# A change to a kernel

A Trainium2 kernel in Tile. Each change is traced through the code before it is run; then its result is given, and at the end why.

## The inputs

The reference program's inputs, by name, type and shape:

~~~text
x: float32 [16, 192, 64, 64]
L0_conv_ln1_w: float32 [192]
L0_conv_ln1_b: float32 [192]
L0_conv_in_proj_w: float32 [384, 192]
L0_conv_in_proj_b: float32 [384]
L0_conv_dw_k: float32 [192, 1, 3, 3]
L0_conv_le_k: float32 [192, 1, 3, 3]
L0_conv_decay_logits: float32 [4, 192]
L0_conv_mix_logits: float32 [4, 192]
L0_conv_input_scale: float32 [4, 192]
L0_conv_bn_w: float32 [192]
L0_conv_bn_b: float32 [192]
L0_conv_out_proj_w: float32 [192, 192]
L0_conv_out_proj_b: float32 [192]
L0_conv_ln2_w: float32 [192]
L0_conv_ln2_b: float32 [192]
L0_conv_fc1_w: float32 [768, 192]
L0_conv_fc1_b: float32 [768]
L0_conv_fc2_w: float32 [192, 768]
L0_conv_fc2_b: float32 [192]
L1_conv_w1: float32 [48, 192]
L1_conv_gamma: float32 [48]
L1_conv_beta: float32 [48]
L1_conv_running_mean: float32 [48]
L1_conv_running_var: float32 [48]
L1_conv_w2: float32 [1728, 48]
L1_conv_b2: float32 [1728]
L1_conv_bias: float32 [192]
~~~

## The kernel

This version passes the check below.

~~~python
from contextlib import ExitStack
import concourse.bass as bass
import concourse.tile as tile
from concourse import mybir
from concourse.masks import make_identity
from concourse._compat import with_exitstack
F32 = mybir.dt.float32
AF = mybir.ActivationFunctionType
ALU = mybir.AluOpType
AX = mybir.AxisListType
PSUM = bass.MemoryType.PSUM
C = 192
HW = 64
NPIX = HW * HW
RW = HW + 2
CH = 512
CR = CH // HW
NCH = NPIX // CH
GR = 2 * CR
NG = HW // GR
NFC = 6
RED = 48
NTAP = 4
GC = 8
NCG = C // GC
BR = 16
NB = HW // BR
AR = CR // 2
PARTS = ((1, 6), (6, 12), (12, 18), (18, NCG))
(LN1W, LN1B, INB, GTB, DW, LE, DEC, MIX, ISC, BNW, BNB, OUTB, LN2W, LN2B, FC2B, BIAS, B2) = (
    0, 1, 2, 3, 4, 13, 22, 26, 30, 34, 35, 36, 37, 38, 39, 40, 41)
NPRM = 50
@with_exitstack
def conv_block_kernel(ctx: ExitStack, tc: tile.TileContext, x, prm, w_in, w_out, w_fc1, b_fc1, w_fc2, w1, bn1, w2, out):
    nc = tc.nc
    n_img_all = x.shape[0]
    n_pairs = n_img_all // 2
    n_half = n_img_all // 2
    xv = x.rearrange("b c h w -> b c (h w)")
    ov = out.rearrange("b c h w -> b c (h w)")
    HALF = (slice(0, 64), slice(64, 128))
    ORDER = {mybir.EngineType.PE, mybir.EngineType.DVE, mybir.EngineType.Activation, mybir.EngineType.SP,
             mybir.EngineType.Pool}
    def stt(o, in0, scalar, in1, **kw):
        nc.vector.scalar_tensor_tensor(o, in0, scalar, in1, ALU.mult, ALU.add, **kw)
    def load_cls3(dst, src):
        v = src.rearrange("(t p) n -> p t n", p=64)
        nc.sync.dma_start(dst[0:64], v)
        nc.sync.dma_start(dst[64:128], v)
    cp = ctx.enter_context(tc.tile_pool(name="const", bufs=1))
    dram = ctx.enter_context(tc.tile_pool(name="dram", bufs=1, space=bass.MemoryType.DRAM))
    GE = 2 * GC * BR
    pg_d = [dram.tile([n_half, NB, 2 * HW, (hi - lo) * GE], F32, tag=f"pg_d{i}", name=f"pg_d{i}")
            for i, (lo, hi) in enumerate(PARTS)]
    mixed_d = dram.tile([n_half, NB, 2 * HW, NCG, GC * BR], F32, tag="mixed_d", name="mixed_d")
    dv_d = dram.tile([NCG, 3, 128, GC], F32, tag="dv_d", name="dv_d")
    lv_d = dram.tile([NCG, 2, 5, 128, GC // 2], F32, tag="lv_d", name="lv_d")
    pt3 = cp.tile([128, 3, NPRM], F32, tag="pt3", name="pt3")
    eps5 = cp.tile([128, 1], F32, tag="eps5", name="eps5")
    eps6 = cp.tile([128, 1], F32, tag="eps6", name="eps6")
    k2 = ctx.enter_context(tc.tile_pool(name="k2", bufs=1))
    wo = k2.tile([128, C], F32, tag="wo", name="wo")
    wo2 = k2.tile([128, 3, 128], F32, tag="wo2", name="wo2")
    wf1 = k2.tile([128, 3, NFC * 128], F32, tag="wf1", name="wf1")
    wf2 = k2.tile([128, NFC, C], F32, tag="wf2", name="wf2")
    bf1 = k2.tile([128, NFC], F32, tag="bf1", name="bf1")
    w1t = k2.tile([128, 3, RED], F32, tag="w1t", name="w1t")
    w2t = k2.tile([RED, NTAP, C], F32, tag="w2t", name="w2t")
    b1 = k2.tile([RED, 4], F32, tag="b1", name="b1")
    s1 = k2.tile([RED, 1], F32, tag="s1", name="s1")
    pv = k2.tile([128, 2, NPRM], F32, tag="pv", name="pv")
    mean_bd = k2.tile([128, 128], F32, tag="mean_bd", name="mean_bd")
    def load_weights(k):
        if k == 0:
            for q in HALF:
                nc.gpsimd.memset(mean_bd[q, q], 1.0 / C)
            nc.sync.dma_start(wo, w_out[0:128])
            for q in HALF:
                nc.sync.dma_start(wo2[q, :, q], w_out[128:C].rearrange("k (t m) -> k t m", m=64))
        elif k == 1:
            load_cls3(wf1, w_fc1)
        elif k == 2:
            nc.sync.dma_start(wf2, w_fc2.rearrange("(m p) c -> p m c", p=128))
        elif k == 3:
            nc.sync.dma_start(bf1, b_fc1)
            load_cls3(w1t, w1)
            nc.sync.dma_start(w2t, w2[:, 0:NTAP, :])
        else:
            nc.sync.dma_start(b1, bn1)
            nc.sync.dma_start(pv[:, 0], prm[0:128])
            for q in HALF:
                nc.sync.dma_start(pv[q, 1], prm[128:C])
    def finish_weights(k, pb):
        if k == 0:
            nc.scalar.activation(s1, b1[:, 3:4], AF.Sqrt, bias=eps5[0:RED])
            nc.vector.reciprocal(s1, s1)
            nc.vector.tensor_mul(s1, s1, b1[:, 0:1])
            for m in range(NFC):
                for t in range(3):
                    nc.tensor.matmul(pb[:, m:m + 1], wf1[0:64, t, 128 * m:128 * m + 128],
                                     pt3[0:64, t, LN2B:LN2B + 1], start=(t == 0), stop=(t == 2))
            nc.vector.tensor_add(bf1, bf1, pb[:, 0:NFC])
        else:
            nc.vector.tensor_scalar_mul(wf1[:, k - 1], wf1[:, k - 1], pt3[:, k - 1, LN2W:LN2W + 1])
    n_blk = n_half * NB
    NPG = n_blk * GE
    lowp = ctx.enter_context(tc.tile_pool(name="low", bufs=1))
    low = lowp.tile([128, NPG + 5 * HW * (GC // 2)], F32, tag="low", name="low")
    pg_even = low[:, 0:NPG].rearrange("p (n k c j) -> p n k c j", k=2, c=GC, j=BR)
    lm_even = low[:, NPG:].rearrange("p (k m c) -> p k m c", k=5, m=HW)
    tiles3 = lambda a: a.rearrange("p (t n) -> p t n", t=3)
    y_low = low[:, 0:6 * CH].rearrange("p (t w e) -> p t w e", t=3, w=2)
    x2s = [tiles3(low[:, (6 + 3 * i) * CH:(9 + 3 * i) * CH]) for i in range(2)]
    mxs = [tiles3(low[:, (12 + 3 * i) * CH:(15 + 3 * i) * CH]) for i in range(2)]
    early = ExitStack()
    ce = early.enter_context(tc.tile_pool(name="early", bufs=1))
    ident = ce.tile([128, 128], F32, tag="ident", name="ident")
    ones = ce.tile([128, 128], F32, tag="ones", name="ones")
    bias_g = ce.tile([128, C], F32, tag="bias_g", name="bias_g")
    dec_b = ce.tile([128, 2, C // 2], F32, tag="dec_b", name="dec_b")
    bias_q = ce.tile([128, 3, C // 2], F32, tag="bias_q", name="bias_q")
    stats = ce.tile([128, C, 6], F32, tag="stats", name="stats")
    mask = ce.tile([128, 2, 1, HW], F32, tag="mask", name="mask")
    dev = ce.tile([128, 2, C], F32, tag="dev", name="dev")
    mats = [{"dm": ce.tile([128, 3, HW, GC], F32, tag=f"dm{i}", name=f"dm{i}")} for i in range(2)]
    mats[0]["lm"] = lm_even
    bn_sc = cp.tile([128, 2], F32, tag="bn_sc", name="bn_sc")
    bn_bi = cp.tile([128, 2], F32, tag="bn_bi", name="bn_bi")
    mv = cp.tile([128, 2, 2], F32, tag="mv", name="mv")
    def load_dm(g):
        for i, q in enumerate(HALF):
            v = dv_d[g, :, 0:1, :]
            src = bass.AP(v.tensor, v.offset, [[GC, HW], [128 * GC, 3], [1, HW * GC]])
            (nc.sync, nc.gpsimd)[i].dma_start(mats[g % 2]["dm"][q].rearrange("p k m c -> p k (m c)"), src)
    def load_lm(g):
        n = GC // 2
        for i, q in enumerate(HALF):
            v = lv_d[g, i, :, 0:1, :]
            src = bass.AP(v.tensor, v.offset, [[n, HW], [128 * n, 5], [1, HW * n]])
            (nc.sync, nc.gpsimd)[i].dma_start(mats[g % 2]["lm"][q].rearrange("p k m c -> p k (m c)"), src)
    def load_x2(n):
        p, c = divmod(n, NCH)
        lo, hi = c * CH, (c + 1) * CH
        for i, q in enumerate(HALF):
            nc.sync.dma_start(x2s[n % 2][q], xv[2 * p + i, :, lo:hi].rearrange("(t p) n -> p t n", p=64))
    def load_y(n, y, queue, ts=(0, 1, 2)):
        p, c = divmod(n, NCH)
        for t, q, i, c0 in ((0, slice(0, 128), 0, 0), (1, slice(0, 128), 1, 0), (2, HALF[0], 0, 128), (2, HALF[1], 1, 128)):
            if t in ts:
                nq = (q.stop - q.start) // 32
                ih, i8 = divmod(2 * p + i, n_half)
                v = mixed_d[i8, c // 2, HALF[ih]].rearrange("w g e -> w (g e)")[:, c0 * BR:(c0 + 32 * nq) * BR]
                for wh in range(2):
                    queue.dma_start(y[q, t, wh], v[32 * wh:32 * wh + 32].rearrange("w (q e) -> q w e", q=nq))
    with ExitStack() as stage:
        ka = stage.enter_context(tc.tile_pool(name="ka", bufs=1))
        wi = ka.tile([128, 3, NCG, 2, GC], F32, tag="wi", name="wi")
        lo = slice(0, 64)
        w0 = wf2.rearrange("p m c -> p (m c)").rearrange("p (t n) -> p t n", t=3)
        room = wf1.rearrange("p t m -> p (t m)")
        cut = lambda p, at_, n: room[0:p, at_:at_ + n]
        dg = cut(64, 768, 576).rearrange("p (t k n) -> p t k n", t=3, k=3)
        lnb = cut(64, 1344, 384).rearrange("p (t n) -> p t n", t=3)
        mean_w = cut(64, 0, 128)
        dcol, imp = cut(64, 1728, 64), cut(64, 1792, 64)
        indt, svt = cut(3, 1984, 128), cut(3, 2112, C)
        dec = ka.tile([64, 3, 4], F32, tag="dec", name="dec")
        gain = ka.tile([64, 3, 4], F32, tag="gain", name="gain")
        tmp = ka.tile([64, 3, 4], F32, tag="tmp", name="tmp")
        red = ka.tile([64, 3], F32, tag="red", name="red")
        bp = ka.tile([64, 3], F32, tag="bp", name="bp")
        sv = ka.tile([64, 3, 3, 3], F32, tag="sv", name="sv")
        ind = ka.tile([128, 3], F32, tag="ind", name="ind")
        gts = {}
        def bank():
            return psa.tile([128, CH], F32, tag="pb", name="pb")
        def projection_weights():
            by_group = lambda v: v.rearrange("p (k g c) -> p g k c", k=2, c=GC)
            flat = lambda v: v.rearrange("p g k c -> p (g k c)")
            for t in range(3):
                nc.vector.tensor_scalar_mul(wi[:, t], by_group(w0[:, t]), pt3[:, t, LN1W:LN1W + 1])
            pc = bank()
            for t in range(3):
                nc.tensor.matmul(pc[:, 0:2 * C], mean_w, flat(wi[lo, t]), start=(t == 0), stop=(t == 2))
            return lambda: [nc.vector.tensor_sub(flat(wi[:, t]), flat(wi[:, t]), pc[:, 0:2 * C]) for t in range(3)]
        def decays():
            nc.scalar.activation(dec, pt3[lo, :, DEC:DEC + 4], AF.Sigmoid)
            nc.vector.tensor_scalar(dec, dec, 0.05, 0.995, ALU.max, ALU.min)
            nc.scalar.activation(tmp, pt3[lo, :, ISC:ISC + 4], AF.Tanh)
            nc.vector.tensor_scalar_add(tmp, tmp, 1.0)
            nc.vector.tensor_reduce(red, pt3[lo, :, MIX:MIX + 4], AX.X, ALU.max)
            for t in range(3):
                nc.vector.tensor_scalar(gain[:, t], pt3[lo, t, MIX:MIX + 4], red[:, t:t + 1], None, ALU.subtract)
            nc.scalar.activation(gain, gain, AF.Exp)
        def gains():
            nc.vector.tensor_reduce(red, gain, AX.X, ALU.add)
            nc.vector.reciprocal(red, red)
            nc.vector.tensor_mul(gain, gain, tmp)
            nc.vector.tensor_scalar(tmp, dec, -1.0, 1.0, ALU.mult, ALU.add)
            nc.vector.tensor_mul(gain, gain, tmp)
            for t in range(3):
                nc.vector.tensor_scalar_mul(gain[:, t], gain[:, t], red[:, t:t + 1])
        def diagonals(t):
            for k, v in enumerate((pt3[lo, t, GTB:GTB + 1], dec[:, t, 2:3], dec[:, t, 3:4])):
                nc.vector.tensor_scalar_mul(dg[:, t, k], ident[lo, lo], v)
            nc.vector.tensor_scalar_mul(lnb[:, t], ones[lo], pt3[lo, t, LN1B:LN1B + 1])
        def gate_bias():
            pb = bank()
            for t in range(3):
                nc.tensor.matmul(pb[:, 0:C], lnb[:, t], w0[lo, t, C:2 * C], start=(t == 0), stop=False)
            for t in range(3):
                nc.tensor.matmul(pb[:, 64 * t:64 * t + 64], ones[lo], dg[:, t, 0], start=False, stop=(t == 2))
            nc.vector.tensor_copy(bias_g, pb[:, 0:C])
        def by_half(dst, src):
            for i, q in enumerate(HALF):
                nc.vector.tensor_copy(dst[q].rearrange("p (g c) -> p g c", c=GC // 2),
                                      src[q].rearrange("p (g i c) -> p g i c", i=2, c=GC // 2)[:, :, i])
        def decay_rows():
            pd = bank()[:, 0:2 * C].rearrange("p (k c) -> p k c", k=2)
            for t in range(3):
                for k in range(2):
                    nc.tensor.matmul(pd[:, k, 64 * t:64 * t + 64], ones[lo], dg[:, t, 1 + k],
                                     start=(t == 0 and k == 0), stop=(t == 2 and k == 1))
            for k in range(2):
                by_half(dec_b[:, k], pd[:, k])
        def projection_bias():
            pbp = bank()
            for t in range(3):
                for u in range(3):
                    nc.tensor.matmul(pbp[lo, t:t + 1], w0[lo, u, 64 * t:64 * t + 64], pt3[lo, u, LN1B:LN1B + 1],
                                     start=(u == 0), stop=(u == 2))
            nc.vector.tensor_add(bp, pbp[lo, 0:3], pt3[lo, :, INB])
            nc.vector.memset(ind, 1.0)
            nc.vector.tensor_add(ind[:, 1:2], ident[:, 63:64], ident[:, 127:128])
            nc.vector.tensor_add(ind[:, 2:3], ident[:, 0:1], ident[:, 64:65])
        def tap_sums(t):
            taps9 = pt3[lo, t, DW:DW + 9].rearrange("p (i j) -> p j i", j=3)
            for k, rr in enumerate((slice(0, 3), slice(1, 3), slice(0, 2))):
                nc.vector.tensor_reduce(sv[:, t, k, 1:3], taps9[:, 0::2, rr], AX.X, ALU.add)
                nc.vector.tensor_reduce(sv[:, t, k, 0:1], taps9[:, 1:2, rr], AX.X, ALU.add)
                nc.vector.tensor_add(sv[:, t, k, 0:1], sv[:, t, k, 0:1], sv[:, t, k, 1:2])
                nc.vector.tensor_add(sv[:, t, k, 0:1], sv[:, t, k, 0:1], sv[:, t, k, 2:3])
            nc.vector.tensor_scalar_mul(sv[:, t], sv[:, t], bp[:, t:t + 1])
            nc.vector.tensor_scalar_mul(sv[:, t, :, 1:3], sv[:, t, :, 1:3], -1.0)
        def columns():
            pi = bank()
            nc.tensor.transpose(pi[0:3, 0:128], ind, ident)
            nc.vector.tensor_copy(indt, pi[0:3, 0:128])
        def sums_across(k):
            pr = bank()
            for t in range(3):
                nc.tensor.transpose(pr[0:3, 64 * t:64 * t + 64], sv[:, t, k], ident[lo, lo])
            nc.vector.tensor_copy(svt, pr[0:3, 0:C])
        def conv_bias(k):
            pq = bank()
            nc.tensor.matmul(pq[:, 0:C], indt, svt, start=True, stop=True)
            by_half(bias_q[:, k], pq[:, 0:C])
        slot = lambda k: cut(64, 384 * (k % 2), 384).rearrange("p (t n) -> p t n", t=3)
        def vector(k):
            gv = slot(k)
            nc.vector.memset(gv, 0.0)
            if k < 3:
                nc.vector.tensor_copy(gv[:, :, 62:65], pt3[lo, :, DW + 3 * k:DW + 3 * k + 3])
            elif k < 6:
                le = pt3[lo, :, LE + 3 * (k - 3):LE + 3 * (k - 3) + 3]
                nc.vector.tensor_copy(gv[:, :, 62:65], le[:, :, ::-1])
            else:
                nc.vector.tensor_copy(gv[:, :, 63:64], gain[:, :, k - 4:k - 3])
        def runs(t):
            gv = slot(4)
            if t == 0:
                nc.vector.memset(imp, 0.0)
            for k, vec in ((0, gv[:, t, 63:127]), (1, gv[:, t, 63::-1])):
                run = cut(64, 1856 + 64 * k, 64)
                nc.vector.tensor_scalar_mul(dcol, ones[lo, 0:64], dec[:, t, k:k + 1])
                nc.vector.tensor_copy(imp[:, 0:1], gain[:, t, k:k + 1])
                nc.vector.tensor_tensor_scan(run, dcol, imp, 0.0, ALU.mult, ALU.add)
                nc.vector.tensor_add(vec, vec, run)
        def positions(k):
            pg = bank()
            for t in range(3):
                nc.tensor.transpose(pg[:, 64 * t:64 * t + 64], slot(k)[:, t], ident[lo, lo])
            gts[k] = ka.tile([128, C], F32, tag="gt", name="gt", bufs=2)
            nc.scalar.copy(gts[k], pg[:, 0:C])
        def store_vector(k, part):
            queue = (nc.sync, nc.gpsimd)[part % 2]
            if k < 3:
                n = NCG // 2
                queue.dma_start(dv_d[part * n:part * n + n, k].rearrange("g s c -> s g c"),
                                  gts[k].rearrange("s (g c) -> s g c", c=GC)[:, part * n:part * n + n])
            else:
                n = NCG // 4
                queue.dma_start(lv_d[part * n:part * n + n, :, k - 3].rearrange("g i s c -> s (g i) c"),
                                  gts[k].rearrange("s (g c) -> s g c", c=GC // 2)[:, 2 * part * n:2 * part * n + 2 * n])
        side = {}
        def beside(n, f, *args):
            side.setdefault(n, []).append((f, args))
        beside(0, decays)
        beside(1, gains)
        for t in range(3):
            beside(2 + t, diagonals, t)
        beside(5, gate_bias)
        beside(6, decay_rows)
        beside(7, projection_bias)
        for t in range(3):
            beside(8 + t, tap_sums, t)
        beside(8, columns)
        for k in range(3):
            beside(11 + 2 * k, sums_across, k)
            beside(12 + 2 * k, conv_bias, k)
        for k, n in enumerate((9, 11, 13, 15, 19, 24, 28, 32)):
            beside(n, vector, k)
            if k == 4:
                for t in range(3):
                    beside(n + 1 + t, runs, t)
            end = n + (5 if k == 4 else 2)
            beside(end, positions, k)
            for part in range(2 if k < 3 else 4):
                beside(end + 1 + part, store_vector, k, part)
        for k in range(5):
            beside(40 + k, load_weights, k)
        beside(46, load_dm, 0)
        beside(47, load_lm, 0)
        beside(48, load_dm, 1)
        beside(50, lambda: finish_weights(0, bank()))
        for k in range(3):
            beside(51 + k, finish_weights, k + 1, None)
        xp = stage.enter_context(tc.tile_pool(name="xa", bufs=4))
        sp = stage.enter_context(tc.tile_pool(name="sa", bufs=2))
        stg = stage.enter_context(tc.tile_pool(name="stg", bufs=2))
        psa = stage.enter_context(tc.tile_pool(name="psa", bufs=1, space=PSUM))
        n_ac = n_pairs * NCH
        per = BR // AR
        xr = x.rearrange("b (t p) (j u r) w -> b u p t j (r w)", p=64, u=2, r=2)
        ast = [dict() for _ in range(n_ac)]
        stag = {}
        def load_a(n):
            blk, part = divmod(n, per)
            p, u = divmod(blk, 2)
            xa = xp.tile([128, 3, CH], F32, tag="xa", name="xa")
            for i, q in enumerate(HALF):
                for t in range(3):
                    (nc.sync, nc.gpsimd)[i].dma_start(
                        xa[q, t].rearrange("p (g n) -> p g n", n=128), xr[2 * p + i, u, :, t, part * AR:(part + 1) * AR])
            ast[n]["xa"] = xa
        def pixels(n, t, g):
            return ast[n]["xa"][:, t, g * 128:(g + 1) * 128]
        def turn(n):
            xt = psa.tile([128, 3, AR, 128], F32, tag="xt", name="ps_xt")
            for t in range(3):
                for g in range(AR):
                    nc.tensor.transpose(xt[:, t, g], pixels(n, t, g), ident)
            ast[n].update(xt=xt, st6=sp.tile([128, AR, 2, 6], F32, tag="st6", name="st6"),
                          mv=sp.tile([128, AR, 2, 2], F32, tag="mva", name="mva"))
        def variance(n, g):
            s = ast[n]
            for i, q in enumerate(HALF):
                nc.vector.bn_stats(s["st6"][:, g, i], s["xt"][:, :, g, q])
                nc.vector.bn_aggr(s["mv"][:, g, i], s["st6"][:, g, i])
        def deviation(n):
            rs = sp.tile([128, AR, 2], F32, tag="rsa", name="rsa")
            nc.scalar.activation(rs, ast[n]["mv"][:, :, :, 1], AF.Sqrt, bias=eps6)
            nc.vector.reciprocal(rs, rs)
            ast[n]["rs"] = rs
        def project(n):
            blk, part = divmod(n, per)
            if part == 0:
                both_i = stg.tile([128, 2, 2 * C, BR], F32, tag="stg", name="stg")
                stag[blk] = [both_i[:, i] for i in range(2)]
            for g in range(AR):
                ps = [psa.tile([128, 2 * C], F32, tag=f"pj{i}", name=f"ps_pj{i}", bufs=2) for i in range(2)]
                for t in range(3):
                    for i, q in enumerate(HALF):
                        nc.tensor.matmul(ps[i], pixels(n, t, g)[q], wi[q, t].rearrange("p g k c -> p (g k c)"),
                                         start=(t == 0), stop=(t == 2))
                if n + 1 < n_ac:
                    variance(n + 1, g)
                j, rs = part * AR + g, ast[n]["rs"]
                nc.vector.tensor_scalar_mul(stag[blk][0][:, :, j], ps[0], rs[:, g, 0:1])
                nc.scalar.activation(stag[blk][1][:, :, j], ps[1], AF.Copy, scale=rs[:, g, 1:2])
        def each(blk):
            p, u = divmod(blk, 2)
            for i in range(2):
                ih, i8 = divmod(2 * p + i, n_half)
                for par, q in enumerate(HALF):
                    yield i, par, q, i8, 2 * u + par, HALF[ih]
        def store_first(blk):
            for i, par, q, i8, b, qh in each(blk):
                (nc.gpsimd, nc.sync)[par].dma_start(pg_even[qh, i8 * NB + b].rearrange("p k c j -> p (k c j)"),
                                                    stag[blk][i][q, 0:2 * GC].rearrange("p o j -> p (o j)"))
        def store(blk, d, queues):
            lo_, hi_ = PARTS[d]
            for i, par, q, i8, b, qh in each(blk):
                queues[par].dma_start(pg_d[d][i8, b, qh],
                                      stag[blk][i][q, lo_ * 2 * GC:hi_ * 2 * GC].rearrange("p o j -> p (o j)"))
        with tc.manual_schedule(engines=ORDER):
            for dst, src in ((pt3, prm), (w0, w_in)):
                v = src.rearrange("(t p) n -> p t n", p=64)
                nc.sync.dma_start(dst[HALF[0]], v)
                nc.scalar.dma_start(dst[HALF[1]], v)
            make_identity(nc, ident)
            nc.vector.memset(mean_w, 1.0 / C)
            nc.vector.memset(ones, 1.0)
            nc.vector.memset(eps6, 1e-6)
            nc.vector.memset(eps5, 1e-5)
            nc.vector.memset(mask, 1.0)
            for k, r in ((0, 0), (1, HW - 1)):
                nc.vector.memset(mask[:, k, :, r:r + 1], 0.0)
            nc.gpsimd.memset(mean_bd, 0.0)
            nc.gpsimd.memset(wo2, 0.0)
            for c in range(3):
                load_a(c)
            centre = projection_weights()
            turn(0)
            for g in range(AR):
                variance(0, g)
            centre()
            deviation(0)
            for n in range(n_ac):
                if n + 3 < n_ac:
                    load_a(n + 3)
                blk, part = divmod(n, per)
                if blk:
                    if part == 0:
                        store_first(blk - 1)
                    store(blk - 1, part, (nc.gpsimd, nc.sync))
                    if part == per - 1:
                        stag.pop(blk - 1)
                if n + 1 < n_ac:
                    turn(n + 1)
                project(n)
                if n + 1 < n_ac:
                    deviation(n + 1)
                for f, args in side.pop(n, ()):
                    f(*args)
            store_first(blk)
            store(blk, 0, (nc.gpsimd, nc.sync))
            for d in range(1, len(PARTS)):
                store(blk, d, (nc.gpsimd, nc.gpsimd))
    with ExitStack() as stage:
        pg_odd = []
        kb = stage.enter_context(tc.tile_pool(name="kb", bufs=1))
        pg_odd.append(kb.tile([128, n_blk, 2, GC, BR], F32, tag="pg_o0", name="pg_o0"))
        wb = stage.enter_context(tc.tile_pool(name="wb", bufs=2))
        kc = stage.enter_context(tc.tile_pool(name="kc", bufs=1))
        psb = stage.enter_context(tc.tile_pool(name="psb", bufs=2, space=PSUM))
        n_bp = C // 2
        hp_ = GC // 2
        grp = [dict() for _ in range(NCG)]
        bst = [dict() for _ in range(n_bp)]
        def load_pg(g):
            s = grp[g]
            if g == 2:
                pg_odd.append(kc.tile([128, n_blk, 2, GC, BR], F32, tag="pg_o1", name="pg_o1"))
            s["pg"] = pg_even if g % 3 == 0 else pg_odd[g % 3 - 1]
            if g:
                d = [lo_ <= g < hi_ for lo_, hi_ in PARTS].index(True)
                lo_ = (g - PARTS[d][0]) * GE
                nc.sync.dma_start(s["pg"].rearrange("p n k c j -> p n (k c j)"),
                                  pg_d[d][:, :, :, lo_:lo_ + GE].rearrange("i b p e -> p (i b) e"))
        def depthwise(k):
            g, c = divmod(k, hp_)
            s = grp[g]
            ps = psb.tile([128, 2, CH], F32, tag="d", name="ps_d", bufs=2)
            def part(di, src, dst, stop=False):
                for ih, q in enumerate(HALF):
                    for i, o in enumerate(HALF):
                        ch = c + hp_ * i
                        nc.tensor.matmul(dst(ps[o, ih]), mats[g % 2]["dm"][q, di + 1, :, ch], src(s["pg"][q, :, 0, ch]),
                                         start=(di == 0), stop=stop)
            blocks = lambda a: a.rearrange("p (i b) j -> p i b j", b=NB)
            rows4 = lambda a: a.rearrange("p (i j b) -> p i b j", b=NB, j=BR)
            part(0, blocks, rows4)
            part(-1, lambda a: blocks(a)[:, :, 0:NB - 1], lambda a: rows4(a)[:, :, 1:NB])
            part(-1, lambda a: blocks(a)[:, :, NB - 1, 0:BR - 1], lambda a: rows4(a)[:, :, 0, 1:BR])
            part(1, lambda a: blocks(a)[:, :, 1:NB], lambda a: rows4(a)[:, :, 0:NB - 1])
            part(1, lambda a: blocks(a)[:, :, 0, 1:BR], lambda a: rows4(a)[:, :, NB - 1, 0:BR - 1], True)
            q = wb.tile([128, 2, CH], F32, tag="q", name="q", bufs=3)
            edge = lambda a, r: a.rearrange("p k (i h) -> p k i h", h=HW)[:, :, :, r]
            nc.scalar.activation(q, ps, AF.Identity, bias=bias_q[:, 0, k:k + 1])
            for e, r in ((1, 0), (2, HW - 1)):
                nc.scalar.activation(edge(q, r), edge(ps, r), AF.Identity, bias=bias_q[:, e, k:k + 1])
            bst[k]["q"] = q
        def tables(k):
            bst[k]["tab"] = []
            for d in range(2):
                tab = wb.tile([128, 2 * CH], F32, tag=f"tab{d}", name=f"tab{d}")
                nc.scalar.activation(tab.rearrange("p (n h) -> p n h", h=HW), mask[:, d].broadcast_to([128, n_img_all, HW]),
                                     AF.Copy, scale=dec_b[:, d, k:k + 1])
                bst[k]["tab"].append(tab)
        def scans(k):
            q = bst[k]["q"].rearrange("p i n -> p (i n)")
            bst[k]["v"] = []
            for d in range(2):
                tab = bst[k]["tab"][d]
                v = wb.tile([128, 2, CH], F32, tag=f"v{d}", name=f"v{d}")
                vf = v.rearrange("p i n -> p (i n)")
                if d == 0:
                    nc.vector.tensor_tensor_scan(vf, tab, q, 0.0, ALU.mult, ALU.add)
                else:
                    nc.vector.tensor_tensor_scan(vf[:, ::-1], tab[:, ::-1], q[:, ::-1], 0.0, ALU.mult, ALU.add)
                bst[k]["v"].append(v)
        def lmul(k, m, src, dst, start, stop):
            g, c = divmod(k, hp_)
            for i, q in enumerate(HALF):
                for ih, o in enumerate(HALF):
                    nc.tensor.matmul(dst(bst[k]["ps"][i][o]), mats[g % 2]["lm"][q, m, :, c], src(q, ih), start=start, stop=stop)
        def local(k):
            bst[k]["ps"] = [psb.tile([128, CH], F32, tag="l", name="ps_l", bufs=4) for _ in range(2)]
            img = lambda a: a.rearrange("p (n h) -> p n h", h=HW)
            q = bst[k]["q"]
            lmul(k, 1, lambda h, ih: q[h, ih], lambda a: a, True, False)
            lmul(k, 0, lambda h, ih: img(q[h, ih])[:, :, 0:HW - 1], lambda a: img(a)[:, :, 1:HW], False, False)
            lmul(k, 2, lambda h, ih: img(q[h, ih])[:, :, 1:HW], lambda a: img(a)[:, :, 0:HW - 1], False, False)
        def vertical(k):
            for d in range(2):
                lmul(k, 3 + d, lambda h, ih: bst[k]["v"][d][h, ih], lambda a: a, False, d == 1)
        def sigmoid(k):
            g, c = divmod(k, hp_)
            bst[k]["sg"] = []
            for i in range(2):
                ch = c + hp_ * i
                n = g * GC + ch
                sg = wb.tile([128, CH], F32, tag="sg", name="sg", bufs=4)
                nc.scalar.activation(sg.rearrange("p (i j b) -> p i j b", b=NB, j=BR),
                                     grp[g]["pg"][:, :, 1, ch].rearrange("p (i b) j -> p i j b", b=NB),
                                     AF.Sigmoid, bias=bias_g[:, n:n + 1])
                bst[k]["sg"].append(sg)
        def gate(k):
            g, c = divmod(k, hp_)
            s = grp[g]
            blocks = lambda a: a.rearrange("p (n j) -> p n j", j=BR)
            for i in range(2):
                ch = c + hp_ * i
                o = s["pg"][:, :, 0, ch]
                nc.vector.tensor_mul(o, blocks(bst[k]["ps"][i]), blocks(bst[k]["sg"][i]))
                nc.vector.bn_stats(stats[:, g * GC + ch], o)
            bst[k].clear()
            if c == hp_ - 1:
                for i0, i1 in ((0, n_half),) if g < NCG - 1 else ((0, 2), (2, n_half)):
                    nc.gpsimd.dma_start(mixed_d[i0:i1, :, :, g].rearrange("i b p e -> p (i b) e"),
                                        s["pg"][:, i0 * NB:i1 * NB, 0].rearrange("p n c j -> p n (c j)"))
                s.clear()
        def batch_norm(cls):
            chs = (slice(0, 128), slice(128, C))[cls]
            n = chs.stop - chs.start
            means = stats.rearrange("p c (e k) -> p k e c", k=3)[:, 1, :, chs]
            sums2 = stats.rearrange("p c (e k) -> p k e c", k=3)[:, 2, :, chs]
            dv = dev[:, :, chs]
            pm = psb.tile([128, CH], F32, tag="l", name="pm", bufs=4)
            for e in range(2):
                nc.tensor.matmul(pm[:, 0:n], ones, means[:, e], start=(e == 0), stop=(e == 1))
            nc.vector.scalar_tensor_tensor(dv, pm[:, 0:n].unsqueeze(1).broadcast_to([128, 2, n]), -1.0 / 256.0, means,
                                           ALU.mult, ALU.add)
            nc.vector.tensor_mul(dv, dv, dv)
            nc.vector.scalar_tensor_tensor(dv, sums2, 2.0 / (n_half * HW), dv, ALU.mult, ALU.add)
            pq = psb.tile([128, CH], F32, tag="l", name="pq", bufs=4)
            for part in (slice(0, 128),) if cls == 0 else HALF:
                for j, src in enumerate((means, dv)):
                    for e in range(2):
                        nc.tensor.matmul(pq[part, j:j + 1], src[:, e], ones[:, 0:1], start=(e == 0), stop=(e == 1))
            nc.vector.tensor_scalar_mul(mv[:, cls], pq[:, 0:2], 1.0 / 256.0)
            sc, bi = bn_sc[:, cls:cls + 1], bn_bi[:, cls:cls + 1]
            nc.scalar.activation(sc, mv[:, cls, 1:2], AF.Sqrt, bias=eps5)
            nc.vector.reciprocal(sc, sc)
            nc.vector.tensor_mul(sc, sc, pv[:, cls, BNW:BNW + 1])
            nc.vector.tensor_mul(bi, sc, mv[:, cls, 0:1])
            nc.vector.tensor_sub(bi, pv[:, cls, BNB:BNB + 1], bi)
        with tc.manual_schedule(engines=ORDER):
            load_pg(0)
            load_pg(1)
            load_pg(2)
            mats[1]["lm"] = kc.tile([128, 5, HW, hp_], F32, tag="lm1", name="lm1")
            load_lm(1)
            for k in range(-2, n_bp + 1):
                if 0 <= k + 1 < n_bp:
                    tables(k + 1)
                if k >= 1:
                    vertical(k - 1)
                    gate(k - 1)
                    g, c = divmod(k, hp_)
                    if c == 0 and 0 < g < NCG - 1:
                        load_lm(g + 1)
                    if c == 0 and g + 2 < NCG:
                        load_pg(g + 2)
                    if c == hp_ - 2 and g + 2 < NCG:
                        load_dm(g + 2)
                if 0 <= k + 1 < n_bp:
                    scans(k + 1)
                if k + 2 < n_bp:
                    depthwise(k + 2)
                if 0 <= k < n_bp:
                    local(k)
                    sigmoid(k)
                if k == n_bp - 5 * hp_:
                    batch_norm(0)
                if k == n_bp - hp_:
                    load_y(0, y_low, nc.sync, (0, 1))
                    load_x2(0)
                    load_x2(1)
            load_y(0, y_low, nc.sync, (2,))
            batch_norm(1)
    early.close()
    k3 = ctx.enter_context(tc.tile_pool(name="k3", bufs=1))
    n_img = 2
    ximg = [k3.tile([128, 3, HW + 1, RW], F32, tag=f"ximg{i}", name=f"ximg{i}") for i in range(n_img)]
    def border(xi):
        nc.gpsimd.memset(xi[:, :, 0:1], 0.0)
        nc.gpsimd.memset(xi[:, :, :, 0:1], 0.0)
        nc.gpsimd.memset(xi[:, :, :, RW - 1:RW], 0.0)
    spare = ximg[1].rearrange("p t h w -> p (t h w)")
    ys = {n // 2: spare[:, (n - 2) * 3 * CH:n * 3 * CH].rearrange("p (t w e) -> p t w e", t=3, w=2) for n in range(2, NCH, 2)}
    ys[0] = y_low
    pool2 = k3.tile([128, 3, 2], F32, tag="pool2", name="pool2")
    hp2 = ctx.enter_context(tc.tile_pool(name="h2", bufs=2))
    wp = ctx.enter_context(tc.tile_pool(name="w2", bufs=1))
    op = ctx.enter_context(tc.tile_pool(name="o2", bufs=2))
    ps2 = ctx.enter_context(tc.tile_pool(name="ps2", bufs=1, space=PSUM))
    n_ch = n_pairs * NCH
    NPS = NFC // 2
    st = [dict() for _ in range(n_ch)]
    pst = [dict() for _ in range(n_pairs)]
    def both(ps, w, rhs, start, stop):
        for i, q in enumerate(HALF):
            nc.tensor.matmul(ps[q], w(i), rhs(i), start=start, stop=stop)
    def img_of(n):
        r = 1 + (n % NCH) * CR
        return ximg[(n // NCH) % n_img][:, :, r:r + CR, 1:1 + HW]
    def rows(a):
        return a.rearrange("p (h w) -> p h w", w=HW)
    def load(n):
        if n >= 2:
            load_x2(n)
        st[n].update(x2=x2s[n % 2])
    def load_mixed(n):
        if n % 2 == 0 and n >= NCH:
            ys[n // 2] = y_low
            load_y(n, y_low, nc.sync)
    def unmix(n):
        c, y = n % NCH, ys[n // 2]
        mx = mxs[n % 2]
        r0 = (c % 2) * CR
        for t in range(3):
            blocks = y[:, t].rearrange("p wh (c j) -> p j wh c", j=BR)[:, r0:r0 + CR]
            nc.vector.transpose(mx[:, t].rearrange("p (r wh w) -> p r wh w", wh=2, w=32), blocks)
        st[n].update(mx=mx)
    def bn_gelu(n):
        mx = st[n]["mx"]
        nc.scalar.activation(mx[:, 0:2], mx[:, 0:2], AF.Gelu, bias=bn_bi[:, 0:1], scale=bn_sc[:, 0:1])
        nc.scalar.activation(mx[:, 2], mx[:, 2], AF.Gelu, bias=bn_bi[:, 1:2], scale=bn_sc[:, 1:2])
    def out_proj(n, t):
        s, img = st[n], img_of(n)
        ps = ps2.tile([128, CH], F32, tag="a", name="ps_o")
        both(ps, lambda i: wo[:, 64 * t:64 * t + 64], lambda i: s["mx"][:, i], True, False)
        both(ps, lambda i: wo2[:, t, HALF[i]], lambda i: s["mx"][:, 2], False, True)
        nc.vector.scalar_tensor_tensor(img[:, t], rows(ps), pt3[:, t, OUTB:OUTB + 1], rows(s["x2"][:, t]),
                                       ALU.add, ALU.add)
        if t == 1:
            s["sm"] = hp2.tile([128, CH], F32, tag="sm", name="sm")
            nc.vector.tensor_add(rows(s["sm"]), img[:, 0], img[:, 1])
        if t == 2:
            nc.vector.tensor_add(rows(s["sm"]), rows(s["sm"]), img[:, 2])
    def center(n):
        s = st[n]
        pm = ps2.tile([128, CH], F32, tag="a", name="ps_m")
        both(pm, lambda i: mean_bd[:, HALF[i]], lambda i: s["sm"], True, True)
        h = hp2.tile([128, 3, CH], F32, tag="h2", name="h2")
        nc.vector.tensor_sub(h.rearrange("p t (h w) -> p t h w", w=HW), img_of(n),
                             rows(pm).unsqueeze(1).broadcast_to([128, 3, CR, HW]))
        sq = wp.tile([128, 3, CH], F32, tag="sq2", name="sq2")
        nc.scalar.activation(sq, h, AF.Square)
        sm = hp2.tile([128, CH], F32, tag="sm", name="sm_sq")
        nc.vector.tensor_add(sm, sq[:, 0], sq[:, 1])
        nc.vector.tensor_add(sm, sm, sq[:, 2])
        s.update(h=h, sm=sm)
    def normalize(n):
        s = st[n]
        pw = ps2.tile([128, CH], F32, tag="a", name="ps_v")
        both(pw, lambda i: mean_bd[:, HALF[i]], lambda i: s["sm"], True, True)
        rs = hp2.tile([128, CH], F32, tag="rs2", name="rs2", bufs=1)
        nc.scalar.activation(rs, pw, AF.Sqrt, bias=eps6)
        nc.vector.reciprocal(rs, rs)
        nc.vector.tensor_mul(s["h"], s["h"], rs.unsqueeze(1).broadcast_to([128, 3, CH]))
    def first(n, k):
        s = st[n]
        s["gl", k] = []
        for m in (2 * k, 2 * k + 1):
            pf = ps2.tile([128, 2, CH], F32, tag="f1", name="ps_f1", bufs=2)
            for t in range(3):
                for i, q in enumerate(HALF):
                    nc.tensor.matmul(pf[:, i], wf1[q, t, 128 * m:128 * m + 128], s["h"][q, t],
                                     start=(t == 0), stop=(t == 2))
            gl = wp.tile([128, 2, CH], F32, tag="gl", name="gl", bufs=4)
            nc.scalar.activation(gl, pf, AF.Gelu, bias=bf1[:, m:m + 1])
            s["gl", k].append(gl)
    def second(n, k):
        s = st[n]
        if k == 0:
            s["po"] = [ps2.tile([128, CH], F32, tag="f2", name="ps_f2", bufs=3) for _ in range(3)]
        for j, gl in enumerate(s.pop(("gl", k))):
            m = 2 * k + j
            for t in range(3):
                both(s["po"][t], lambda i: wf2[:, m, 64 * t:64 * t + 64], lambda i: gl[:, i], m == 0, m == NFC - 1)
    def final(n):
        p, c = divmod(n, NCH)
        if c == 0:
            pst[p]["sums"] = hp2.tile([128, 3, NCH], F32, tag="sums", name="sums")
        img = img_of(n)
        for t in range(3):
            nc.vector.scalar_tensor_tensor(img[:, t], rows(st[n]["po"][t]), pt3[:, t, FC2B:FC2B + 1], img[:, t],
                                           ALU.add, ALU.add, accum_out=pst[p]["sums"][:, t, c:c + 1])
        st[n].clear()
    def pooled(p):
        s = pst[p]
        pool = hp2.tile([128, 3], F32, tag="pool", name="pool")
        nc.vector.tensor_reduce(pool, s["sums"], AX.X, ALU.add)
        for i, q in enumerate(HALF):
            nc.vector.tensor_scalar_mul(pool2[q, :, i], pool[q], 1.0 / NPIX)
    def squeeze(p):
        s = pst[p]
        pt = ps2.tile([128, CH], F32, tag="a", name="ps_t")
        for t in range(3):
            nc.tensor.matmul(pt[0:RED, 0:2], w1t[:, t], pool2[:, t], start=(t == 0), stop=(t == 2))
        red = hp2.tile([RED, 2], F32, tag="red2", name="red2")
        nc.vector.tensor_scalar(red, pt[0:RED, 0:2], b1[:, 2:3], s1, ALU.subtract, ALU.mult)
        nc.vector.tensor_scalar(red, red, b1[:, 1:2], 0.0, ALU.add, ALU.max)
        s["red"] = red
    def excite(p):
        s = pst[p]
        pk = ps2.tile([128, 3, NTAP, 1], F32, tag="a", name="ps_k")
        for t in range(3):
            for k in range(NTAP):
                both(pk[:, t, k], lambda i: w2t[:, k, 64 * t:64 * t + 64], lambda i: s["red"][:, i:i + 1], True, True)
        taps = hp2.tile([128, 3, NTAP], F32, tag="taps", name="taps")
        nc.vector.tensor_add(taps, pk[:, :, :, 0], pt3[:, :, B2:B2 + NTAP])
        s["taps"] = taps
    def dynamic(p, g, t):
        xi, taps, r = ximg[p % n_img], pst[p]["taps"], g * GR
        o = op.tile([128, GR, HW], F32, tag="o", name="o")
        for k in range(NTAP):
            src = xi[:, t, r + k // 3:r + k // 3 + GR, k % 3:k % 3 + HW]
            w = taps[:, t, k:k + 1]
            if k == 0:
                nc.scalar.activation(o, src, AF.Identity, bias=pt3[:, t, BIAS:BIAS + 1], scale=w)
            else:
                stt(o, src, w, o)
        for i, q in enumerate(HALF):
            nc.gpsimd.dma_start(ov[2 * p + i, 64 * t:64 * t + 64, r * HW:(r + GR) * HW], o[q].rearrange("p h w -> p (h w)"))
    def at(f, n, *a):
        if 0 <= n < n_ch:
            f(n, *a)
    pieces = []
    def piece():
        if pieces:
            dynamic(*pieces.pop(0))
    with tc.manual_schedule(engines=ORDER):
        for n in range(-3, n_ch + 2):
            ended = (n - 1) // NCH if n >= NCH and (n - 1) % NCH == NCH - 1 else None
            if n == -3:
                for c in range(2, NCH, 2):
                    load_y(c, ys[c // 2], nc.gpsimd)
                border(ximg[0])
                nc.vector.memset(pool2, 0.0)
            if n == NCH - 3:
                border(ximg[1])
            at(load, n + 3)
            at(unmix, n + 3)
            at(load_mixed, n + 4)
            at(first, n, 0)
            at(bn_gelu, n + 3)
            at(out_proj, n + 2, 0)
            piece()
            at(second, n - 1, NPS - 1)
            at(final, n - 1)
            if ended is not None:
                pooled(ended)
            at(center, n + 1)
            at(first, n, 1)
            if ended is not None:
                squeeze(ended)
            at(out_proj, n + 2, 1)
            at(second, n, 0)
            piece()
            at(normalize, n + 1)
            at(first, n, 2)
            if ended is not None:
                excite(ended)
                pieces += [(ended, g, t) for g in range(NG) for t in range(3)]
            at(out_proj, n + 2, 2)
            at(second, n, 1)
        while pieces:
            piece()
def _layout(i):
    import numpy as np
    f = {k: np.asarray(v) for k, v in i.items()}
    p0, p1 = "L0_conv_", "L1_conv_"
    col = lambda v: v.reshape(C, -1)
    prm = [f[p0 + "ln1_w"], f[p0 + "ln1_b"], f[p0 + "in_proj_b"][:C], f[p0 + "in_proj_b"][C:], f[p0 + "dw_k"],
           f[p0 + "le_k"], f[p0 + "decay_logits"].T, f[p0 + "mix_logits"].T, f[p0 + "input_scale"].T, f[p0 + "bn_w"],
           f[p0 + "bn_b"], f[p0 + "out_proj_b"], f[p0 + "ln2_w"], f[p0 + "ln2_b"], f[p0 + "fc2_b"], f[p1 + "bias"],
           f[p1 + "b2"]]
    laid = {
        "x": f["x"],
        "prm": np.concatenate([col(v) for v in prm], axis=1),
        "w_in": f[p0 + "in_proj_w"].T,
        "w_out": f[p0 + "out_proj_w"].T,
        "w_fc1": f[p0 + "fc1_w"].T,
        "b_fc1": f[p0 + "fc1_b"].reshape(NFC, 128).T,
        "w_fc2": f[p0 + "fc2_w"].T,
        "w1": f[p1 + "w1"].T,
        "bn1": np.stack([f[p1 + n] for n in ("gamma", "beta", "running_mean", "running_var")], axis=1),
        "w2": f[p1 + "w2"].reshape(C, 9, RED).transpose(2, 1, 0),
    }
    return {k: np.ascontiguousarray(v) for k, v in laid.items()}
def kernel(**inputs):
    import concourse.bacc as _bacc
    from concourse.bass_utils import run_bass_kernel_spmd as _run
    nc = _bacc.Bacc("TRN2", target_bir_lowering=False, num_devices=1)
    arrays, args = {}, []
    for name, a in _layout(inputs).items():
        arrays[f"in_{name}_dram"] = a
        args.append(nc.dram_tensor(f"in_{name}_dram", a.shape, mybir.dt.from_np(a.dtype), kind="ExternalInput").ap())
    args.append(nc.dram_tensor("out_0_dram", inputs["x"].shape, F32, kind="ExternalOutput").ap())
    with tile.TileContext(nc) as tc:
        conv_block_kernel(tc, *args)
    r = _run(nc, [arrays], core_ids=[0])
    return r.results[0]["out_0_dram"]
~~~

## The check

Each version is built for the chip and then run in the instruction-level simulator with its race detector on. The run must end, and the outputs must be finite and agree with the reference within bounds. A version can fail by a data race, a semaphore race, a deadlock, NaN or inf, wrong values, a read of memory that it has not written, or a refusal by the build. The simulator fills memory that was never written with NaN and refuses most reads of bytes that still belong to an earlier tile. Tile gives a tile its slot at its first write; tiles of one tag take their slots in the order in which the code first writes them, while other ready work may be reordered; a deadlock over slots is found when the kernel is built. The race detector takes semaphore waits and drains, with what follows from them, as order. Queue order serves between TensorE's matmuls and transposes, except in the row-tile case below; on another engine it does not order a compute instruction's write after an earlier compute instruction's read, whatever the distance. It also counts as data races, when nothing orders them, two engines on one PSUM bank and 32-partition quadrant, reads included; two matmuls from different row tiles of one tiling mode into one bank and quadrant; and two Pool instructions in which different Q7 cores both read or both write the same 16 partitions, the cores being counted from each operand's start partition. A wait on an engine's compute instruction covers its earlier compute instructions. Most reads of SBUF or PSUM bytes last written under another tensor's name are refused, padding included.

## Change 1, to the kernel above

~~~diff
--- before.py
+++ after.py
@@ -60,7 +60,7 @@
     eps6 = cp.tile([128, 1], F32, tag="eps6", name="eps6")
     k2 = ctx.enter_context(tc.tile_pool(name="k2", bufs=1))
     wo = k2.tile([128, C], F32, tag="wo", name="wo")
-    wo2 = k2.tile([128, 3, 128], F32, tag="wo2", name="wo2")
+    wo2 = k2.tile([128, C], F32, tag="wo2", name="wo2")
     wf1 = k2.tile([128, 3, NFC * 128], F32, tag="wf1", name="wf1")
     wf2 = k2.tile([128, NFC, C], F32, tag="wf2", name="wf2")
     bf1 = k2.tile([128, NFC], F32, tag="bf1", name="bf1")
@@ -76,7 +76,7 @@
                 nc.gpsimd.memset(mean_bd[q, q], 1.0 / C)
             nc.sync.dma_start(wo, w_out[0:128])
             for q in HALF:
-                nc.sync.dma_start(wo2[q, :, q], w_out[128:C].rearrange("k (t m) -> k t m", m=64))
+                nc.sync.dma_start(wo2[q], w_out[128:C])
         elif k == 1:
             load_cls3(wf1, w_fc1)
         elif k == 2:
@@ -151,7 +151,8 @@
                 ih, i8 = divmod(2 * p + i, n_half)
                 v = mixed_d[i8, c // 2, HALF[ih]].rearrange("w g e -> w (g e)")[:, c0 * BR:(c0 + 32 * nq) * BR]
                 for wh in range(2):
-                    queue.dma_start(y[q, t, wh], v[32 * wh:32 * wh + 32].rearrange("w (q e) -> q w e", q=nq))
+                    qd, k = (q, wh) if t < 2 else (HALF[wh], i)
+                    queue.dma_start(y[qd, t, k], v[32 * wh:32 * wh + 32].rearrange("w (q e) -> q w e", q=nq))
     with ExitStack() as stage:
         ka = stage.enter_context(tc.tile_pool(name="ka", bufs=1))
         wi = ka.tile([128, 3, NCG, 2, GC], F32, tag="wi", name="wi")
@@ -407,7 +408,6 @@
             for k, r in ((0, 0), (1, HW - 1)):
                 nc.vector.memset(mask[:, k, :, r:r + 1], 0.0)
             nc.gpsimd.memset(mean_bd, 0.0)
-            nc.gpsimd.memset(wo2, 0.0)
             for c in range(3):
                 load_a(c)
             centre = projection_weights()
@@ -641,8 +641,10 @@
         mx = mxs[n % 2]
         r0 = (c % 2) * CR
         for t in range(3):
-            blocks = y[:, t].rearrange("p wh (c j) -> p j wh c", j=BR)[:, r0:r0 + CR]
-            nc.vector.transpose(mx[:, t].rearrange("p (r wh w) -> p r wh w", wh=2, w=32), blocks)
+            kinds = ("p k (c j) -> p j k c", "p (r k w) -> p r k w") if t < 2 else ("p k (c j) -> p k j c", "p (k r w) -> p k r w")
+            blocks = y[:, t].rearrange(kinds[0], j=BR)
+            blocks = blocks[:, r0:r0 + CR] if t < 2 else blocks[:, :, r0:r0 + CR]
+            nc.vector.transpose(mx[:, t].rearrange(kinds[1], k=2, w=32), blocks)
         st[n].update(mx=mx)
     def bn_gelu(n):
         mx = st[n]["mx"]
@@ -650,11 +652,19 @@
         nc.scalar.activation(mx[:, 2], mx[:, 2], AF.Gelu, bias=bn_bi[:, 1:2], scale=bn_sc[:, 1:2])
     def out_proj(n, t):
         s, img = st[n], img_of(n)
-        ps = ps2.tile([128, CH], F32, tag="a", name="ps_o")
-        both(ps, lambda i: wo[:, 64 * t:64 * t + 64], lambda i: s["mx"][:, i], True, False)
-        both(ps, lambda i: wo2[:, t, HALF[i]], lambda i: s["mx"][:, 2], False, True)
-        nc.vector.scalar_tensor_tensor(img[:, t], rows(ps), pt3[:, t, OUTB:OUTB + 1], rows(s["x2"][:, t]),
-                                       ALU.add, ALU.add)
+        ps = ps2.tile([128, 2, CH], F32, tag="f1", name="ps_o", bufs=2)[:, :, 0:CH // 2]
+        cols = lambda a: a.rearrange("p r (k w) -> p r k w", k=2)
+        for wh, qr in enumerate(HALF):
+            for i, q in enumerate(HALF):
+                nc.tensor.matmul(ps[q, wh], wo2[qr, 64 * t:64 * t + 64], s["mx"][qr, 2, 256 * i:256 * i + 256],
+                                 start=True, stop=False)
+        for wh in range(2):
+            for i, q in enumerate(HALF):
+                nc.tensor.matmul(ps[q, wh].rearrange("p (r w) -> p r w", w=32), wo[:, 64 * t:64 * t + 64],
+                                 cols(rows(s["mx"][:, i]))[:, :, wh], start=False, stop=True)
+        for wh in range(2):
+            nc.vector.scalar_tensor_tensor(cols(img[:, t])[:, :, wh], ps[:, wh].rearrange("p (r w) -> p r w", w=32),
+                                           pt3[:, t, OUTB:OUTB + 1], cols(rows(s["x2"][:, t]))[:, :, wh], ALU.add, ALU.add)
         if t == 1:
             s["sm"] = hp2.tile([128, CH], F32, tag="sm", name="sm")
             nc.vector.tensor_add(rows(s["sm"]), img[:, 0], img[:, 1])
~~~

### Trace

1. The hunks, in order.
   - `wo2` becomes `[128, C]`, 768 bytes per partition instead of 1536, same tag in pool `k2`.
   - `load_weights(0)` fills `wo2[q]` for both halves from `w_out[128:C]`.
   - `load_y`: for t=2 the destination is `y[HALF[wh], 2, i]` instead of `y[HALF[i], 2, wh]`.
   - The Pool memset of `wo2` is removed.
   - `unmix`: for t=2 the free order is k, row, column.
   - `out_proj`: the PSUM tile moves from tag "a" (one bank) to tag "f1" (two banks, 2 slots). There are four K=64 matmuls, four K=128 matmuls and two DVE adds.

2. Is all of `wo2` written now that its memset is gone? The loads write `wo2[0:64]` and `wo2[64:128]`, each [64, 192], and the source `w_out[128:192]` is [64, 192]. The only reads are `wo2[qr, 64 * t:64 * t + 64]`, whose last column is 191. The block-diagonal zeros are no longer read. The memset's only consumers were those DMAs and the old matmuls. `mean_bd` keeps its own memset and fills.

3. `load_y` shapes. The view gives [.., 512] per `y[q, t, wh]`, because 6*512 columns divide into 3*2*512. For t=2, `q` spans 64 partitions, so nq=2. The source slice is 32*2*16 = 1024 columns by 32 w, rearranged to [2, 32, 512]. The destination `y[HALF[wh], 2, i]` is [64, 512], as before. The conditional expression picks one tuple, so t<2 still gives `(q, wh)`.

4. Is t=2 fully covered? The pairs (i, wh) = (0,0), (0,1), (1,0), (1,1) go to (low half, k=0), (high, 0), (low, 1), (high, 1). That is 128 partitions by 1024 columns, each written once. For the first chunk `load_y(0, ..., (2,))` still comes after the last gate's mixed stores, and it touches the same t=2 columns of `low` (2048 to 3071) as before. Thus the overlap with the older uses of `low` does not change.

5. `unmix` for t=2. Input `"p k (c j) -> p k j c"` is [128, 2, 16, 32], cut by `blocks[:, :, r0:r0 + CR]` to [128, 2, 8, 32] with r0 = 0 or 8. Output `"p (k r w) -> p k r w"` with k=2, w=32 gives r=8, since 2*8*32 = 512. Both have three free dims, the same count as before. Each 32x32 block has w on partitions and 32 channels in the free dim. Partition 64*wh + 32*qq + w becomes 64*wh + 32*qq + channel. So `mx[64*wh + ch, 2, 256*i + 32*r + w]` holds image i, channel 128+ch, pixel column 32*wh+w. For t<2 the strings repeat the old pattern with wh renamed k.

6. `bn_gelu` uses `bn_bi[:, 1:2]` on mx[:, 2]. Partition p must carry channel 128 + p mod 64. `pv[q, 1]` is loaded from `prm[128:C]` in both halves, and `batch_norm(1)` computes `pq[part]` for both halves from channels 128 to 191. Swapping the half from image to wh leaves the channel per partition unchanged.

7. The K=64 matmuls. At wh=0, i=0: lhsT `wo2[0:64, ...]` [64, 64], rhs `mx[0:64, 2, 0:256]`, out `ps[0:64, 0]` [64, 256]. At wh=1, i=1: lhsT at partition 64, rhs `mx[64:128, 2, 256:512]`, out `ps[64:128, 1]`. Both operands share a start partition, and the image equals the output half.

8. The K=128 matmuls. `cols(rows(mx[:, i]))[:, :, wh]` takes 512 to [8, 64] to [8, 2, 32] to [128, 8, 32]; the output view of `ps[q, wh]` is [64, 8, 32]. Column order (r, w) equals the order of step 7, so the sums meet the right pixels. `wo` supplies channels 0 to 127, the rest come from `wo2`: 192 in all.

9. Written bits. Do two groups meet in a zero region? The tile is [128, 2, 512] fp32, so `ps[:, 0]` and `ps[:, 1]` are separate 2 KiB banks. The Trainium skill's PSUM page says `first_mm` clears the bank over the quadrants written. In bank wh, i=0 covers quadrants 0-1 and i=1 quadrants 2-3. One start per region is followed by one accumulate over the same 256 columns. No other group interleaves.

10. Do different row tiles share a bank and quadrant? Row tile 0 (wh=0) writes only bank 0, and row tile 64 (wh=1) only bank 1. In each bank the K=128 matmul follows. It spans all rows, so it is of another tiling mode, and it overlaps the rows of the K=64 one. The skill's TensorE page states that matmuls start and complete in program order. This pair is the newest kind of neighbour here; the check's conflict clause names different row tiles of one mode, which this is not. The slot's earlier user `pf[:, i]` also puts row tile i in bank i, and its Activation read `nc.scalar.activation(gl, pf, ...)` stands between.

11. Engine conflict on a bank. The DVE add for wh=0 reads bank 0 after its matmuls; TensorE may still be writing bank 1, another bank. The next "f1" user waits for the slot's release by both adds. That dependency is generated by Tile.

12. Can the shared tag deadlock? In iteration n the first writes run: two `pf` of `first(n, 0)`, `ps_o` t=0, two `pf`, `ps_o` t=1, two `pf`, `ps_o` t=2. Nine tiles over 2 slots. Each is read by Activation or DVE directly after its matmuls in the code, before the second next tile appears. `second` uses "f2" and its inputs `gl` (4 slots) are unaffected. At n=-2, when `first` does not run, only `ps_o` rotates. Every wait points back in program order, even with all engines in order. Banks: a 1, f1 4, f2 3, total 8.

13. The DVE adds. Out `cols(img[:, t])[:, :, wh]`, in0 `ps[:, wh]` and in1 from x2 are all [128, 8, 32]. One tensor input is in PSUM and one in SBUF, which is legal. All start at partition 0. wh=0 and wh=1 together fill the 64 columns before `img[:, 0]` and `img[:, 1]` are summed into "sm". The write into img precedes `center`, as before.

14. Weighing. Layout, coverage, accumulation and slots all close. The riskiest new access is the K=128 accumulate on top of the K=64 row-64 matmul in bank 1. It is closed by in-order matmul completion, the K=128 matmul being of another tiling mode than the K=64 one; `ps[q, wh]` ties each K=64 row tile to its own bank. The forecast is a pass.

Verdict before the run: it passes the check (chance of passing: 88 in 100).

### Result

The version passed the check. It also gave the right result on a Trainium2 chip.

## Why change 1 passed

A near version failed with a data race:

~~~text
PsumBankConflict: PSUM bank conflict (core 0): PE WRITE(ps_o_12295) and the earlier PE WRITE(ps_o_12295) both use PSUM bank 0, partitions 0-31, and nothing orders them: the earlier instruction is PE instruction #6240 and engine PE is only synchronized with PE instructions through #6239. PSUM collision: two Tensor Engine matmuls from different row tiles (stationary operands at SBUF partitions 0 and 64, tiling mode 64x64) write the same PSUM bank quadrant (partitions 0-63 and 0-63) without ordering. The PE array runs different row tiles of one tiling mode concurrently; on trn2 this is NRT error 1004 (PSUM_COLLISION) at 4 or more fp32 columns per matmul and silently wrong sums at 1-2 columns.
[cut]
~~~

From that version to this one:

~~~diff
--- before.py
+++ after.py
@@ -653,13 +653,17 @@
     def out_proj(n, t):
         s, img = st[n], img_of(n)
-        ps = ps2.tile([128, CH], F32, tag="a", name="ps_o")
+        ps = ps2.tile([128, 2, CH], F32, tag="f1", name="ps_o", bufs=2)[:, :, 0:CH // 2]
+        cols = lambda a: a.rearrange("p r (k w) -> p r k w", k=2)
         for wh, qr in enumerate(HALF):
             for i, q in enumerate(HALF):
-                nc.tensor.matmul(ps[q].rearrange("p (r k w) -> p r k w", k=2, w=32)[:, :, wh], wo2[qr, 64 * t:64 * t + 64],
-                                 s["mx"][qr, 2, 256 * i:256 * i + 256].rearrange("p (r w) -> p r w", w=32),
+                nc.tensor.matmul(ps[q, wh], wo2[qr, 64 * t:64 * t + 64], s["mx"][qr, 2, 256 * i:256 * i + 256],
                                  start=True, stop=False)
-        both(ps, lambda i: wo[:, 64 * t:64 * t + 64], lambda i: s["mx"][:, i], False, True)
-        nc.vector.scalar_tensor_tensor(img[:, t], rows(ps), pt3[:, t, OUTB:OUTB + 1], rows(s["x2"][:, t]),
-                                       ALU.add, ALU.add)
+        for wh in range(2):
+            for i, q in enumerate(HALF):
+                nc.tensor.matmul(ps[q, wh].rearrange("p (r w) -> p r w", w=32), wo[:, 64 * t:64 * t + 64],
+                                 cols(rows(s["mx"][:, i]))[:, :, wh], start=False, stop=True)
+        for wh in range(2):
+            nc.vector.scalar_tensor_tensor(cols(img[:, t])[:, :, wh], ps[:, wh].rearrange("p (r w) -> p r w", w=32),
+                                           pt3[:, t, OUTB:OUTB + 1], cols(rows(s["x2"][:, t]))[:, :, wh], ALU.add, ALU.add)
         if t == 1:
             s["sm"] = hp2.tile([128, CH], F32, tag="sm", name="sm")
~~~

The easiest break is the split of the 64-channel product into two K=64 matmuls per output half. Their stationary operands `wo2[qr, ...]` start at partitions 0 and 64, so they are different row tiles of one mode. What keeps them apart is the two-bank tile `ps2.tile([128, 2, CH], F32, tag="f1", ...)` with output `ps[q, wh]`: row tile 0 writes only the first bank and row tile 64 only the second.

The near version used a one-bank tile of tag "a" and wrote `ps[q]...[:, :, wh]`, disjoint columns of one bank. Its message names two `ps_o` matmuls, stationary partitions 0 and 64, mode 64x64, both on partitions 0-63; likely the i=0 matmuls of wh=0 and wh=1. Disjoint columns do not help: the rule, in the message and the PSUM page, is per bank and quadrant.

That layout held a second fault, not run: the wh=1 `start=True` would clear the written bits of the wh=0 columns, so the `start=False` product would overwrite them. The separate banks remove this too.

The later `wo` matmuls span all 128 rows, hence another tiling mode, and in-order completion of matmuls covers them. The tag "f1" already had two slots of two banks, so the total stays 1 + 4 + 3 = 8 banks.

The trace in hindsight. The forecast was right. Step 10 decided it: row tile 0 stays in bank 0 of the tile and row tile 64 in bank 1, which is exactly what the near version lacked. Step 9 adds the one-start-per-region count. Recounted, nine "f1" tiles per full iteration rotate over 2 slots, and 1 + 4 + 3 banks make 8. Step 10's open point, a K=128 accumulate after a K=64 matmul in the same bank and quadrants, is settled for the checker by the pass and, for this kernel, by the correct chip result. Step 12's reading that the shared tag cannot deadlock is settled by the build.

To carry over. When a contraction is split into K=64 matmuls whose stationary operands start at partitions 0 and 64, check that different row tiles of one tiling mode do not write one PSUM bank and quadrant with nothing ordering them, for instance by giving each row tile its own PSUM bank. Disjoint columns of one bank neither avoid the collision nor protect one group's written bits from the other's start.
